# A change to a kernel

A Trainium2 kernel in raw Bass. Each change is traced through the code before it is run; then its result is given, and at the end why.

## The inputs

From the reference program:

~~~python
kernel_name = 'mk_decoder_postln_d1_seqx_r2_85cf12'
~~~

The reference program's inputs, by name, type and shape:

~~~text
x: float32 [8, 512, 512]
ctx_1024: float32 [8, 512, 512]
L0_attn_w_attn: float32 [1024, 512]
L0_attn_b_attn: float32 [1024]
L0_attn_w_k2: float32 [512, 512]
L0_attn_b_k2: float32 [512]
L0_attn_w_proj: float32 [512, 512]
L0_attn_b_proj: float32 [512]
L0_xattn_Wv: float32 [32, 32]
L0_xattn_Wk: float32 [32, 32]
L0_xattn_Wq: float32 [32, 32]
L0_xattn_Wo: float32 [512, 512]
L0_xattn_bo: float32 [512]
L0_ffn_gate_w: float32 [512, 8]
L0_ffn_w0: float32 [512, 512]
L0_ffn_b0: float32 [512]
L0_ffn_w1: float32 [512, 512]
L0_ffn_b1: float32 [512]
~~~

## The kernel

This version passes the check below. Parts that the changes do not touch are left out, as marked.

~~~python
from contextlib import ExitStack
import numpy as np
import concourse.bass as bass
from concourse import mybir
F32 = mybir.dt.float32
F32R = mybir.dt.float32r
BF16 = mybir.dt.bfloat16
ALU = mybir.AluOpType
ACT = mybir.ActivationFunctionType
AX = mybir.AxisListType.X
BATCH, SEQ, DIM, HEADS, EXPERTS = 8, 512, 512, 16, 8
P = 128
HEAD_DIM = DIM // HEADS
TILES = SEQ // P
GROUPS = DIM // P
PER = P // HEAD_DIM
NG = BATCH * GROUPS
STEPS = GROUPS * TILES
SCALE_SELF = float(HEAD_DIM) ** -0.5
SCALE_CROSS = float(DIM) ** -0.5
LEAK = 0.02
# ... lines 22 to 27 stand in the diff
        self.sem, self.count = sem, 0
class Program:
    ENGINES = ("tensor", "vector", "scalar", "gpsimd", "sync")
    def __init__(self, nc, ctx):
        self.nc, self.ctx = nc, ctx
        self.queue = {e: [] for e in self.ENGINES}
        self.waited = {e: {} for e in self.ENGINES}
    def flag(self, name):
        return Flag(self.ctx.enter_context(self.nc.semaphore(name)))
    def put(self, engine, build, waits=(), flag=None, by=1):
        seen, need = self.waited[engine], {}
        for w in waits:
            if w is not None and seen.get(w[0], 0) < w[1]:
                need[w[0]] = max(need.get(w[0], 0), w[1])
        seen.update(need)
        self.queue[engine].append((list(need.items()), build, flag, by))
        if flag is None:
            return None
        flag.count += by
        return (flag, flag.count)
    def emit(self, engine, eng):
        for need, build, flag, by in self.queue[engine]:
# ... lines 50 to 57 left out
        prog = Program(nc, sems)
# ... lines 59 to 71 left out
class Shared:
    def __init__(self, nc, ctx, prog):
        def sb(name, shape, dt=F32):
            return ctx.enter_context(nc.sbuf_tensor(name, shape, dt))
        self.bank = [ctx.enter_context(nc.psum_tensor(f"bank{i}", [P, 512], F32)) for i in range(8)]
        self.bank_read = [None] * 8
# ... lines 78 to 80 left out
        self.ones = sb("ones", [P, HEAD_DIM])
        self.prog, self.pool_last = prog, None
        self.wall = []
        self.stores = []
        names = ("scores", "scores_t", "pv", "dense", "small_t")
        self.pe = {n: prog.flag(f"pe_{n}") for n in names}
        self.dve = {n: prog.flag(f"dve_{n}") for n in ("max", "split", "norm", "ln", "misc", "ffn")}
        self.act = {n: prog.flag(f"act_{n}") for n in ("exp", "evac", "misc", "ln")}
        self.pool = {n: prog.flag(f"pool_{n}") for n in ("mask", "const", "add")}
        const = self.pool["const"]
        on_pool(self, lambda e: e.memset(self.ident[:, :], 0.0), [], const)
        on_pool(self, lambda e: e.memset(self.identb[:, :], 0.0), [], const)
        on_pool(self, lambda e: e.memset(self.future[:, :], 0.0), [], const)
        on_pool(self, lambda e: e.memset(self.ones[:, :], 1.0), [], const)
        for m in (self.ident, self.identb):
            on_pool(self, lambda e, m=m: e.affine_select(
                out=m[:, :], in_=m[:, :], compare_op=ALU.not_equal, fill=1.0, base=0,
                pattern=[[-1, P]], channel_multiplier=1), [], const)
        self.const = on_pool(self, lambda e: e.affine_select(
            out=self.future[:, :], in_=self.future[:, :], compare_op=ALU.is_ge, fill=NEG, base=0,
            pattern=[[-1, P]], channel_multiplier=1), [], const)
# ... lines 102 to 109 left out
def chain(*gens):
    for gen in gens:
        yield from gen
def part(gen, ns):
    done = 0
    for cost in gen:
        yield cost
        done += cost
        if done >= ns:
            return
# ... lines 120 to 123 left out
    sh.pool_last = sh.prog.put("gpsimd", build, waits=[*waits, sh.pool_last], flag=flag)
    return sh.pool_last
def split(prog, engine_hi, hi, lo, x, waits, flag, act_flag=None):
    if engine_hi == "scalar":
        got = prog.put("scalar", lambda e: e.activation(hi, x, ACT.Copy), waits=waits, flag=act_flag)
    else:
        got = prog.put("vector", lambda e: e.tensor_copy(hi, x), waits=waits, flag=flag)
    return prog.put("vector", lambda e: e.tensor_tensor(lo, x, hi.bitcast(F32), ALU.subtract),
                    waits=[*waits, got], flag=flag)
class Banks:
    def __init__(self, *numbers):
        self.idle = list(numbers)
    def turn(self):
        self.idle.append(self.idle.pop(0))
        return self.idle[-1]
    def hold(self):
        return self.idle.pop(0)
    def release(self, bank):
        self.idle.append(bank)
BANDS = (slice(0, 3, 2), slice(1, 3, 1), slice(0, 4, 3))
class Stacks:
    def __init__(self, nc, ctx, prog, name, operands, ring):
        self.prog, self.ring = prog, ring
        self.tile = [ctx.enter_context(nc.sbuf_tensor(f"{name}{r}", [P, operands, PER, SEQ], F32R))
                     for r in range(ring)]
        self.landed = [[prog.flag(f"{name}_landed{r}_{j}") for j in range(PER)] for r in range(ring)]
        self.shift_landed = [prog.flag(f"{name}_shift_landed{r}") for r in range(ring)]
        self.ready = {}
# ... lines 152 to 154 left out
    def load(self, group, stage, staged):
        slot = group % self.ring
        dst = self.tile[slot]
        h = HEAD_DIM
        for j in range(PER):
            rows = slice(h * j, h * j + h)
            for band, operands in enumerate(BANDS):
                src = stage[rows, operands, :]
                out = dst[h * band:h * band + h, :, j, :].bitcast(F32)
                self.ready[(group, j)] = self.prog.put(
                    "sync", lambda e, src=src, out=out: e.dma_start(out, src),
                    waits=[staged, self.read[slot]], flag=self.landed[slot][j], by=16)
        return [self.ready[(group, j)] for j in range(PER)]
def softmax_attention(sh, prog, stacks, group, kt, causal, scale, ptiles, p_free, p_ready):
    slot = group % stacks.ring
    first = kt * P if causal else 0
    q0 = min(first, SEQ - 256)
    ptile = ptiles[(group * TILES + kt) % (LAG + 1)]
    for j in range(PER):
        b = 2 + sh.st_next
        sh.st_next ^= 1
        bank = sh.bank[b]
        kq = stacks.tile[slot]
        done = prog.put("tensor", lambda e, bank=bank, j=j: e.matmul(
            bank[:, 0:SEQ - q0], kq[0:98, 1, j, kt * P:kt * P + P], kq[0:98, 0, j, q0:SEQ],
            start=True, stop=True),
            waits=[stacks.ready[(group, j)], sh.shift_ready[group], sh.bank_read[b]], flag=sh.pe["scores_t"])
        if kt == TILES - 1 and j == PER - 1:
            stacks.read[slot] = done
        got = prog.put("scalar", lambda e, bank=bank, j=j: e.activation(
            ptile[:, j, 0:SEQ - first], bank[:, first - q0:SEQ - q0], ACT.Exp, scale=scale),
            waits=[done, *p_free, *sh.wall], flag=sh.act["exp"])
        sh.bank_read[b] = got
        if j < PER - 1:
            yield (SEQ - q0) / 2.4
    if causal:
        got = on_pool(sh, lambda e: e.affine_select(
            out=ptile[:, :, 0:P], in_=ptile[:, :, 0:P], compare_op=ALU.is_ge, fill=0.0, base=0,
            pattern=[[0, PER], [1, P]], channel_multiplier=-1), [got], sh.pool["mask"])
    p_ready[(group, kt)] = got
    yield (SEQ - q0) / 2.4
    if kt > 0:
        add_weights(sh, group, kt, causal, ptiles, got)
def add_weights(sh, group, kt, causal, ptiles, ready):
    new = ptiles[(group * TILES + kt) % (LAG + 1)]
    first = kt * P if causal else 0
# ... lines 201 to 207 stand in the diff
    first = kt * P if causal else 0
    for j in range(PER):
        rows = slice(HEAD_DIM * j, HEAD_DIM * j + HEAD_DIM)
        got = prog.put("tensor", lambda e, j=j, rows=rows: e.matmul(
            sh.bank[out_bank][rows, first:SEQ], v(j), ptile[:, j, 0:SEQ - first],
            start=(kt == 0), stop=(kt == TILES - 1), skip_group_check=True),
            waits=[ready, v_ready, sh.bank_read[out_bank] if kt == 0 else None], flag=flag)
    return got
def head_max(sh, prog, stacks, group, j, causal):
    slot, m = group % stacks.ring, sh.negmax[group % 2]
    kq = stacks.tile[slot]
    for qt in range(TILES):
        b = sh.sm_next
        sh.sm_next ^= 1
        bank = sh.bank[b]
        keys = P * (qt + 1) if causal else SEQ
        done = prog.put("tensor", lambda e, bank=bank, qt=qt, keys=keys: e.matmul(
            bank[:, 0:max(keys, 256)], kq[0:96, 0, j, qt * P:qt * P + P], kq[0:96, 1, j, 0:max(keys, 256)],
            start=True, stop=not causal, skip_group_check=True),
            waits=[stacks.ready[(group, j)], sh.bank_read[b]], flag=sh.pe["scores"])
        if causal:
            done = prog.put("tensor", lambda e, bank=bank, qt=qt: e.matmul(
                bank[:, qt * P:qt * P + P], sh.identb[:, :], sh.future[:, :],
                start=False, stop=True, skip_group_check=True),
                waits=[sh.const], flag=sh.pe["scores"])
        col = j * TILES + qt
        got = prog.put("vector", lambda e, bank=bank, keys=keys, col=col: e.reduce_max(
            m[:, col:col + 1], bank[:, 0:keys], AX, negate=True),
            waits=[done, sh.negmax_read[group % 2]], flag=sh.dve["max"])
        sh.bank_read[b] = got
        yield max(keys, 256) / 2.4 + (60 if causal else 0)
    sh.maxed[group] = got
def shift_rows(sh, prog, stacks, group, maxed, bank):
    m, hl, slot = sh.negmax[group % 2], sh.shift[group % 2], group % stacks.ring
    n = PER * TILES
    done = prog.put("tensor", lambda e: e.transpose(sh.bank[bank][0:n, 0:P], m[:, :], sh.ident[:, :]),
                    waits=[maxed, sh.const, sh.bank_read[bank]], flag=sh.pe["small_t"])
    sh.negmax_read[group % 2] = done
    x = sh.bank[bank][0:n, 0:P]
    free = sh.shift_free[group % 2]
    hi = prog.put("scalar", lambda e: e.activation(hl[:, 0, :].bitcast(F32R), x, ACT.Copy),
                  waits=[done, free], flag=sh.act["misc"])
    lo = prog.put("vector", lambda e: e.tensor_tensor(hl[:, 1, :].bitcast(F32R), x, hl[:, 0, :], ALU.subtract),
                  waits=[hi, free], flag=sh.dve["misc"])
    sh.bank_read[bank] = lo
    for part in range(2):
        row = stacks.tile[slot][96 + part:97 + part, 0, :, :].rearrange("p j (t q) -> p (j t) q", q=P)
        got = prog.put("sync", lambda e, row=row, part=part: e.dma_start(row.bitcast(F32), hl[:, part, :]),
# ... lines 256 to 275 stand in the diff
    def transposed(bank, wait):
        for k in range(TILES):
            done = prog.put("tensor", lambda e, k=k: e.transpose(
                sh.bank[bank][:, k * P:k * P + P], total[:, k * P:k * P + P], sh.ident[:, :]),
                waits=[wait, sh.bank_read[bank]], flag=sh.pe["small_t"])
        return done
    bank = dense.turn()
    done = transposed(bank, ready[1])
    inv = prog.put("vector", lambda e: e.reciprocal(
        inverse[:, :], sh.bank[bank][:, :].rearrange("p (a r) -> p a r", r=HEAD_DIM)[:, :, 0]),
        waits=[done, norm["last"]], flag=sh.dve["norm"])
    sh.bank_read[bank] = inv
    wide = prog.put("vector", lambda e: e.tensor_copy(
        total[:, :].rearrange("p (a r) -> p a r", r=HEAD_DIM),
        inverse[:, :].unsqueeze(2).to_broadcast([P, TILES * PER, HEAD_DIM])), waits=[inv, done], flag=sh.dve["norm"])
    yield TILES * 53
    bank2 = dense.turn()
    done = transposed(bank2, wide)
    norm["last"] = sh.bank_read[bank2] = prog.put("vector", lambda e: e.tensor_tensor(
        out, sh.bank[bank2][:, :], raw[:, :], ALU.mult),
        waits=[done, ready[0], out_free], flag=sh.dve["norm"])
    yield TILES * 53
def open_softmax(nc, ctx, prog, sh, stacks, name):
    sb = lambda n, shape: ctx.enter_context(nc.sbuf_tensor(f"{name}_{n}", shape, F32))
# ... lines 300 to 305 stand in the diff
               "inverse": sb("inverse", [P, TILES * PER]), "last": None}
    sh.maxed = {}
    for r in range(stacks.ring):
        got = on_pool(sh, lambda e, r=r: e.memset(stacks.tile[r][96:128, 1, :, :].bitcast(F32), 1.0),
                      sh.wall, sh.pool["const"])
    return got
class LayerNorm:
    def __init__(self, nc, ctx, sh, prog, name):
        sb = lambda n, s: ctx.enter_context(nc.sbuf_tensor(f"{name}_{n}", s, F32))
        self.sh, self.prog = sh, prog
        self.stats, self.mv = sb("stats", [P, TILES, 6]), sb("mv", [P, TILES, 2])
        self.rstd, self.shift, self.power = sb("rstd", [P, TILES]), sb("shift", [P, TILES]), sb("power", [P, TILES])
        self.power_ready = on_pool(sh, lambda e: e.memset(self.power[:, :], -0.5), sh.wall, sh.pool["const"])
        self.applied = None
    def statistics(self, k, r, ready):
        put, flag = self.prog.put, self.sh.dve["ln"]
        g = put("vector", lambda e: e.bn_stats(self.stats[:, k, :], r), waits=[ready, self.applied, *self.sh.wall],
                flag=flag)
        self.last = put("vector", lambda e: e.bn_aggr(self.mv[:, k, :], self.stats[:, k, :]), waits=[g], flag=flag)
    def scales(self):
        put, flag = self.prog.put, self.sh.dve["ln"]
# ... lines 327 to 330 left out
        self.ready = put("vector", lambda e: e.scalar_tensor_tensor(
            out=self.shift[:, :], in0=self.mv[:, :, 0], scalar=-1.0, in1=self.rstd[:, :],
            op0=ALU.mult, op1=ALU.mult), waits=[g], flag=flag)
    def apply(self, k, out, r, waits=()):
        self.applied = self.prog.put("scalar", lambda e: e.activation(
            out, r, ACT.Identity, bias=self.shift[:, k:k + 1], scale=self.rstd[:, k:k + 1]),
            waits=[self.ready, *waits], flag=self.sh.act["ln"])
        return self.applied
def matmul3(prog, out, pairs, waits, flag, start=True, stop=True):
    passes = [(a[x], b[y]) for a, b in pairs for x, y in ((0, 0), (1, 0), (0, 1))]
    for i, (a, b) in enumerate(passes):
        got = prog.put("tensor", lambda e, a=a, b=b, i=i: e.matmul(
            out, a, b, start=start and i == 0, stop=stop and i == len(passes) - 1),
            waits=waits, flag=flag if i == len(passes) - 1 else None)
        if i % 3 == 2 and i < len(passes) - 1:
            yield 3 * SEQ / 2.4
    return got
def load_split_weights(prog, sh, raw, raw_flags, jobs, free):
    got = {}
    for i, (key, hi, lo, src) in enumerate(jobs):
# ... lines 351 to 353 left out
        landed = prog.put("sync", lambda e, tile=tile, src=src: e.dma_start(tile, src),
                          waits=[free[r], *sh.wall], flag=raw_flags[r], by=16)
        got[key] = split(prog, "vector", hi, lo, tile, [landed, *sh.wall], sh.dve["split"])
        free[r] = got[key]
    return got, free
def self_softmax_phase(nc, ctx, prog, sh, t):
    sb = lambda name, shape, dt=F32: ctx.enter_context(nc.sbuf_tensor(name, shape, dt))
    put = prog.put
# ... lines 362 to 368 left out
    stage = [sb(f"stage{i}", [P, 4, SEQ]) for i in range(2)]
    memory = sb("memory", [P, 4, SEQ])
    stacks = Stacks(nc, ctx, prog, "qk", 2, 3)
    pt = [sb(f"pt{i}", [P, PER, SEQ]) for i in range(LAG + 1)]
    v = [sb(f"v{i}", [P, TILES, P]) for i in range(2)]
    v_landed = [prog.flag(f"v_landed{i}") for i in range(2)]
    y_ar = [sb(f"y_ar{i}", [P, SEQ]) for i in range(2)]
    y_stored = [prog.flag(f"y_stored{i}") for i in range(2)]
# ... lines 377 to 383 stand in the diff
    bias_ready = put("vector", lambda e: e.tensor_scalar(bias[:, 2 * GROUPS:], bias[:, 2 * GROUPS:], kscale, None,
                                                         ALU.mult), waits=[landed], flag=sh.dve["misc"])
    jobs = [((w, c), w_hi[:, c, w * DIM:(w + 1) * DIM], w_lo[:, c, w * DIM:(w + 1) * DIM],
             t["w_k2_t"][c * P:c * P + P, :] if w == K2 else t["w_attn_t"][c * P:c * P + P, w * DIM:(w + 1) * DIM])
            for w in (Q, K, K2) for c in range(GROUPS)]
    xt_ready, xt_landed, xt_free = {}, {}, [None, None]
    def fetch_xt(b, c):
        xt_landed[c] = put("sync", lambda e: e.dma_start(raw[c][:, :], t["x_t"][b, c * P:c * P + P, :]),
# ... lines 392 to 402 left out
    def project(g, which):
        b, h = divmod(g, GROUPS)
        bank, st = dense.hold(), stage[g % 2]
# ... lines 406 to 408 left out
        done = yield from matmul3(prog, sh.bank[bank][:, :], pairs,
                                  [w_ready[(which, GROUPS - 1)], xt_ready[b], sh.bank_read[bank]], sh.pe["dense"])
        if which == K2 and h == GROUPS - 1:
            xt_free[b % 2] = done
        column = bias[:, which * GROUPS + h:which * GROUPS + h + 1]
        q_hi, q_lo, k_hi, k_lo = (memory[:, i, :] for i in range(4))
        if which == K2:
            th = put("scalar", lambda e: e.activation(k_lo, sh.bank[bank][:, :], ACT.Tanh, bias=column, scale=kscale),
# ... lines 417 to 422 stand in the diff
                out=k_lo.bitcast(F32R), in0=k_lo, scalar=1.0, in1=k_hi, op0=ALU.add, op1=ALU.subtract),
                waits=[hi], flag=sh.dve["split"])
            memory_free[0] = put("sync", lambda e: e.dma_start(t["memory"][b, h], memory[:, :, :]), waits=[staged],
                                 flag=memory_stored, by=16)
            yield 3 * SEQ / 2.4
            return
        hi, lo = st[:, 2 * which, :], st[:, 2 * which + 1, :]
        x = put("scalar", lambda e: e.activation(lo, sh.bank[bank][:, :], ACT.Identity, bias=column),
# ... lines 431 to 436 stand in the diff
                waits=[x, memory_free[0]], flag=sh.dve["misc"])
            split(prog, "vector", q_hi.bitcast(F32R), q_lo.bitcast(F32R), q_lo, [got], sh.dve["split"])
        staged = split(prog, "vector", hi.bitcast(F32R), lo.bitcast(F32R), lo, [x], sh.dve["split"])
        if which == K:
            stage_free[g % 2] = stacks.load(g, st, staged)
        yield 3 * SEQ / 2.4
    v_ready, v_free = {}, [None, None]
    def load_v(g):
        b, h = divmod(g, GROUPS)
        src = t["x"][b].rearrange("(k p) d -> p k d", p=P)[:, :, h * P:h * P + P]
        v_ready[g] = put("sync", lambda e: e.dma_start(v[g % 2][:, :, :], src), waits=[v_free[g % 2]],
                         flag=v_landed[g % 2], by=16)
    p_free, p_ready = [()] * (LAG + 1), {}
    y_free = [None, None]
    y_raw_ready = {}
    def sums(g, kt):
        u = (g * TILES + kt) % (LAG + 1)
# ... lines 454 to 467 stand in the diff
        y_free[g % 2] = put("sync", lambda e: e.dma_start(t["y_ar"][b, h * P:h * P + P, :], y_ar[g % 2][:, :]),
                            waits=[sh.norm["last"]], flag=y_stored[g % 2], by=16)
# ... lines 470 to 475 stand in the diff
    projections = chain(*(project(g, which) for g in range(NG) for which in (Q, K, K2)))
    quarter = 3 * 3 * GROUPS * (SEQ / 2.4) / TILES
    run(part(projections, 10 * quarter))
    load_v(0)
    load_v(1)
    for n in range(LEAD):
        run(maxima(*divmod(n, PER)))
    pending = []
    for g in range(NG):
        for kt in range(TILES):
            u = (g * TILES + kt) % (LAG + 1)
            ahead = g * TILES + kt + LEAD
            b, step = g // GROUPS, g % GROUPS * TILES + kt
            if b + 1 < BATCH:
                if step < GROUPS:
                    fetch_xt(b + 1, step)
                if 2 <= step < 2 + GROUPS:
                    split_xt(b + 1, step - 2)
            if kt == LAG and 1 <= g and g + 1 < NG:
# ... lines 495 to 512 stand in the diff
                                      *stacks.flags(), *raw_landed, *v_landed) if f.count] + tail
def self_memory_phase(nc, ctx, prog, sh, t):
    sb = lambda name, shape, dt=F32: ctx.enter_context(nc.sbuf_tensor(name, shape, dt))
    put = prog.put
    wp = sb("wproj", [P, GROUPS, DIM])
    bproj = sb("bproj", [P, DIM])
    RING = 3
    stack = [sb(f"ma{r}", [P, 2, PER, SEQ], F32R) for r in range(RING)]
    stack_landed = [prog.flag(f"ma_landed{r}") for r in range(RING)]
    mt = [sb(f"mt{i}", [P, PER, SEQ]) for i in range(LAG + 1)]
# ... lines 523 to 533 left out
    Y2, dense = 4, Banks(5, 6, 7)
    wall = sh.wall
    put("sync", lambda e: e.dma_start(bproj[:, :], t["b_proj"].partition_broadcast(P)), waits=wall, flag=small, by=16)
    small_ready = put("sync", lambda e: e.dma_start(
        wp[:, :, :], t["w_proj_t"].rearrange("(c p) n -> p c n", p=P)), flag=small, by=16)
    for i in range(2):
        xs_zero = on_pool(sh, lambda e, i=i: e.memset(xs[i][:, :, :], 0.0), wall, sh.pool["const"])
    stack_ready, stack_read = {}, [None] * RING
    def load_stack(g):
        b, h = divmod(g, GROUPS)
        r = g % RING
        src = t["memory"][b, h].rearrange("(j p) o q -> p o j q", p=HEAD_DIM)
        for band, operands in enumerate(BANDS):
            rows = slice(HEAD_DIM * band, HEAD_DIM * band + HEAD_DIM)
            for o in range(2):
                one = range(4)[operands][o]
                stack_ready[g] = put("sync", lambda e, rows=rows, o=o, one=one: e.dma_start(
                    stack[r][rows, o, :, :].bitcast(F32), src[:, one, :, :]),
                    waits=[stack_read[r], *wall], flag=stack_landed[r], by=16)
    y_ready, y_free, xs_ready, xs_free = {}, [None] * 3, {}, [None] * 2
    def load_y(g):
        b, h = divmod(g, GROUPS)
        ry = g % 3
        y_ready[g] = put("sync", lambda e: e.dma_start(y_ar[ry][:, :], t["y_ar"][b, h * P:h * P + P, :]),
                         waits=[y_free[ry], *wall], flag=y_landed[ry], by=16)
        r = g % 2
        cols = slice(h * P, h * P + P)
# ... lines 561 to 567 left out
    def values(g):
        bank = dense.turn()
# ... lines 570 to 573 left out
        e_ready[g] = put("vector", lambda e: e.tensor_tensor(
            ev[g % 2][:, :, :].rearrange("p k d -> p (k d)"), xs[g % 2][:, :, :].rearrange("p k d -> p (k d)"),
            sh.bank[bank][:, :], ALU.subtract),
            waits=[done, xs_ready[g], e_free[g % 2], *wall], flag=sh.dve["misc"])
        sh.bank_read[bank] = xs_free[g % 2] = e_ready[g]
        yield TILES * 53
    m_ready, m_free = {}, [None] * (LAG + 1)
    st_next = [0]
    def memory_scores(g, kt):
        u, first = (g * TILES + kt) % (LAG + 1), kt * P
        q0 = min(first, SEQ - 256)
        kq = stack[g % RING]
        for j in range(PER):
            b = st_next[0]
            st_next[0] = (b + 1) % 4
            done = put("tensor", lambda e, b=b, j=j: e.matmul(
                sh.bank[b][:, 0:SEQ - q0], kq[0:96, 1, j, first:first + P], kq[0:96, 0, j, q0:SEQ],
                start=True, stop=True),
                waits=[stack_ready[g], sh.bank_read[b]], flag=sh.pe["scores_t"])
            got = put("scalar", lambda e, b=b, j=j: e.activation(
                mt[u][:, j, 0:SEQ - first], sh.bank[b][:, first - q0:SEQ - q0], ACT.Copy, scale=0.5 * SCALE_SELF),
                waits=[done, m_free[u], *wall], flag=sh.act["exp"])
            sh.bank_read[b] = got
            if j < PER - 1:
                yield (SEQ - q0) / 2.4
        if kt == TILES - 1:
            stack_read[g % RING] = done
        m_ready[(g, kt)] = on_pool(sh, lambda e: e.affine_select(
            out=mt[u][:, :, 0:P], in_=mt[u][:, :, 0:P], compare_op=ALU.is_ge, fill=0.0, base=-1,
            pattern=[[0, PER], [1, P]], channel_multiplier=-1), [got], sh.pool["mask"])
        yield (SEQ - q0) / 2.4
    ysum_ready, ysum_free = {}, [None] * 2
    def memory_sums(g, kt):
        b, h = divmod(g, GROUPS)
        u = (g * TILES + kt) % (LAG + 1)
        got = weighted_sum(sh, prog, mt[u], m_ready[(g, kt)],
                           lambda j: ev[g % 2][:, kt, HEAD_DIM * j:HEAD_DIM * j + HEAD_DIM],
                           e_ready[g], kt, True, Y2, sh.pe["pv"])
        m_free[u] = got
        yield PER * (SEQ - kt * P) / 2.4
# ... lines 614 to 616 left out
        n = put("vector", lambda e: e.tensor_tensor(y[b % 2][:, h, :], sh.bank[Y2][:, :], y_ar[g % 3][:, :], ALU.add),
                waits=[got, y_ready[g], ysum_free[b % 2], *wall], flag=sh.dve["norm"])
        sh.bank_read[Y2] = y_free[g % 3] = ysum_ready[b] = n
    xr_free = [None]
    def fetch_residual(b):
        xr_ready[0] = put("sync", lambda e: e.dma_start(xr[:, :, :], t["x"][b].rearrange("(k p) d -> p k d", p=P)),
                          waits=[xr_free[0], *wall], flag=xr_landed, by=16)
    def project_out(b, k):
        bank = dense.hold()
        x = xr[:, k, :]
        for c in range(GROUPS):
            done = put("tensor", lambda e, c=c: e.matmul(
                sh.bank[bank][:, :], y[b % 2][:, c, k * P:k * P + P], wp[:, c, :],
                start=(c == 0), stop=(c == GROUPS - 1)),
                waits=[ysum_ready[b], small_ready, sh.bank_read[bank]], flag=sh.pe["dense"])
            if c < GROUPS - 1:
                yield 4 * SEQ / 2.4
        if k == TILES - 1:
            ysum_free[b % 2] = done
        got = put("vector", lambda e: e.scalar_tensor_tensor(
            out=x, in0=bproj[:, :], scalar=2.0, in1=x, op0=ALU.mult, op1=ALU.add),
            waits=[xr_ready[0], small_ready], flag=sh.dve["misc"])
        got = put("vector", lambda e: e.tensor_tensor(x, sh.bank[bank][:, :], x, ALU.add),
                  waits=[done, got], flag=sh.dve["misc"])
        sh.bank_read[bank] = got
        dense.release(bank)
        ln.statistics(k, x, got)
        yield 4 * SEQ / 2.4
# ... lines 645 to 650 stand in the diff
        xr_free[0] = put("sync", lambda e: e.dma_start(t["x1"][b].rearrange("(k p) d -> p k d", p=P), xr[:, :, :]),
                         waits=[got], flag=x1_stored, by=16)
    load_y(0)
    load_stack(0)
    load_stack(1)
    run(values(0))
    pending = []
    for g in range(NG):
        b, h = divmod(g, GROUPS)
        for kt in range(TILES):
            if kt == 0 and g + 1 < NG:
                load_y(g + 1)
            if kt == 0 and g + 2 < NG:
# ... lines 664 to 668 left out
            weave(
                (memory_scores(g, kt), 700),
                (memory_sums(*pending.pop(0)) if len(pending) == LAG else None, 900),
                (values(g + 1) if kt == 3 and g + 1 < NG else None, 200),
                (part(outputs, 3400 / 2) if step > 1 and b > 0 else None, 3400 / 2),
            )
            pending.append((g, kt))
    for job in pending:
# ... lines 677 to 680 left out
    sh.wall = [(f, f.count) for f in (*sh.pe.values(), *sh.dve.values(), *sh.act.values(), *sh.pool.values(),
                                      *stack_landed, *y_landed, *xs_landed, xr_landed, x1_stored,
                                      small) if f.count]
def cross_phase(nc, ctx, prog, sh, t):
    sb = lambda name, shape, dt=F32: ctx.enter_context(nc.sbuf_tensor(name, shape, dt))
    put = prog.put
    wall = sh.wall
# ... lines 688 to 698 left out
    pt = [sb(f"cpt{i}", [P, PER, SEQ]) for i in range(LAG + 1)]
# ... lines 700 to 708 left out
    tanh = [sb(f"tanh{i}", [P, DIM]) for i in range(2)]
    lt = sb("logits_t", [EXPERTS, SEQ])
    lg = sb("logits", [P, TILES, EXPERTS])
    gs = {n: sb(f"gate_{n}", [P, TILES]) for n in ("max", "sum", "rest", "keep0", "keep1", "w0", "w1")}
    ge = sb("gate_exp", [P, TILES, EXPERTS])
    gb = sb("gate_beats", [P, TILES, EXPERTS])
    ln2 = LayerNorm(nc, ctx, sh, prog, "ln2")
    ln3 = LayerNorm(nc, ctx, sh, prog, "ln3")
    out_stored = prog.flag("out_stored")
# ... lines 718 to 724 stand in the diff
            d = slice(HEAD_DIM * j, HEAD_DIM * j + HEAD_DIM)
            put("sync", lambda e, i=i, d=d, name=name: e.dma_start(fold[d, i, d], t[name]),
                waits=[zero, *wall], flag=small, by=16)
    put("sync", lambda e: e.dma_start(bo[:, :], t["bo"].partition_broadcast(P)), flag=small, by=16)
    put("sync", lambda e: e.dma_start(be[:, 0, :], t["b0"].partition_broadcast(P)), flag=small, by=16)
    put("sync", lambda e: e.dma_start(be[:, 1, :], t["b1"].partition_broadcast(P)), flag=small, by=16)
    small_ready = put("sync", lambda e: e.dma_start(
        gate_raw[:, :, :], t["gate_w"].rearrange("(c p) n -> p c n", p=P)), flag=small, by=16)
    bank = dense.turn()
    done = put("tensor", lambda e, bank=bank: e.matmul(sh.bank[bank][:, 0:P], fold[:, 0, :], fold[:, 1, :],
                                                       start=True, stop=True),
               waits=[small_ready, *wall], flag=sh.pe["dense"])
    a_ready = split(prog, "vector", a_hi[:, :], a_lo[:, :], sh.bank[bank][:, 0:P], [done, *wall], sh.dve["split"])
    sh.bank_read[bank] = a_ready
    raw_free = [None, None]
    for c in range(GROUPS):
        bank, r = dense.turn(), c % 2
        landed = put("sync", lambda e, r=r, c=c: e.dma_start(raw[r], t["wo_t"][c * P:c * P + P, :]),
                     waits=[raw_free[r], *wall], flag=raw_landed[r], by=16)
        done = put("tensor", lambda e, bank=bank, r=r: e.matmul(sh.bank[bank][:, :], fold[:, 2, :], raw[r],
                                                                start=True, stop=True),
                   waits=[small_ready, landed, sh.bank_read[bank]], flag=sh.pe["dense"])
        raw_free[r] = done
        wo_ready = put("vector", lambda e, bank=bank, c=c: e.tensor_copy(wo[:, c, :], sh.bank[bank][:, :]),
                       waits=[done], flag=sh.dve["misc"])
        sh.bank_read[bank] = wo_ready
    gate_ready = split(prog, "vector", gate_hi[:, :, :], gate_lo[:, :, :], gate_raw[:, :, :], [small_ready],
                       sh.dve["split"])
    def load_expert(i, c):
        r = c % 2
        landed = put("sync", lambda e: e.dma_start(raw[r], t[f"w{i}_t"][c * P:c * P + P, :]),
                     waits=[raw_free[r], *wall], flag=raw_landed[r], by=16)
# ... lines 757 to 760 left out
    def load_x1(b):
        x1_ready[b] = put("sync", lambda e: e.dma_start(
            x1[b % 2][:, :, :], t["x1"][b].rearrange("(k p) d -> p k d", p=P)),
            waits=[x1_free[b % 2], *wall], flag=x1_landed[b % 2], by=16)
    stage_free, x1t_free, keys_here = [()], [None], {}
    v_ready, v_free = {}, [None, None]
    def fetch_keys(g):
        b, h = divmod(g, GROUPS)
        keys_here[g] = put("sync", lambda e: e.dma_start(stage[:, 3, :], t["ctx_t"][b, h * P:h * P + P, :]),
                           waits=[*stage_free[0], *wall], flag=k_landed, by=16)
    def load_values(g):
        b, h = divmod(g, GROUPS)
        src = t["ctx"][b].rearrange("(k p) d -> p k d", p=P)[:, :, h * P:h * P + P]
        v_ready[g] = put("sync", lambda e: e.dma_start(v[g % 2][:, :, :], src), waits=[v_free[g % 2], *wall],
                         flag=v_landed[g % 2], by=16)
    def queries(g):
        b, h = divmod(g, GROUPS)
        bank = dense.turn()
# ... lines 779 to 783 left out
        got = put("scalar", lambda e: e.activation(x1t[:, 0, :], sh.bank[bank][:, :], ACT.Copy),
                  waits=[done, x1t_free[0], *wall], flag=sh.act["evac"])
        got = put("vector", lambda e: e.tensor_tensor(x1t[:, 1, :], sh.bank[bank][:, :],
                                                      x1t[:, 0, :].bitcast(F32), ALU.subtract),
                  waits=[got, x1t_free[0]], flag=sh.dve["split"])
        sh.bank_read[bank] = got
        yield 450
        bank2 = dense.turn()
        done = yield from matmul3(prog, sh.bank[bank2][:, :], [((a_hi[:, :], a_lo[:, :]), (x1t[:, 0, :], x1t[:, 1, :]))],
                       [a_ready, got, sh.bank_read[bank2]], sh.pe["dense"])
# ... lines 794 to 796 left out
        hi = put("scalar", lambda e: e.activation(q_hi.bitcast(F32R), sh.bank[bank2][:, :], ACT.Copy),
# ... lines 798 to 800 left out
        sh.bank_read[bank2] = staged
        stage_free[0] = stacks.load(g, stage, staged)
        yield 3 * SEQ / 2.4
    p_free, p_ready = [()] * (LAG + 1), {}
    y_ready, y_free, y_raw_ready = {}, [None], {}
    def sums(g, kt):
        u = (g * TILES + kt) % (LAG + 1)
        rows = weighted_sum(sh, prog, pt[u], p_ready[(g, kt)],
                            lambda j: v[g % 2][:, kt, HEAD_DIM * j:HEAD_DIM * j + HEAD_DIM],
                            v_ready[g], kt, False, Y, sh.pe["pv"])
        p_free[u] = (rows, sh.add_done[(g, max(kt, 1))])
        if kt == TILES - 1:
            v_free[g % 2] = rows
            y_raw_ready[g] = evacuate(sh, prog, sh.norm["raw"], Y, rows)
        yield 4 * SEQ / 2.4
    def outputs(g):
        b, h = divmod(g, GROUPS)
        yield from normalise(sh, prog, sh.norm, dense, y[:, h, :], (y_raw_ready[g], sh.total_ready[g]), y_free[0])
        y_ready[b] = sh.norm["last"]
# ... lines 820 to 825 stand in the diff
    def project_out(b, k):
        bank = dense.hold()
        x = x1[b % 2][:, k, :]
        biased = on_pool(sh, lambda e: e.tensor_tensor(x, x, bo[:, :], ALU.add), [small_ready, x1_used[b]],
                         sh.pool["mask"])
        for c in range(GROUPS):
            done = put("tensor", lambda e, c=c: e.matmul(
                sh.bank[bank][:, :], y[:, c, k * P:k * P + P], wo[:, c, :],
                start=(c == 0), stop=(c == GROUPS - 1)),
                waits=[y_ready[b], wo_ready, sh.bank_read[bank]], flag=sh.pe["dense"])
            if c < GROUPS - 1:
                yield 4 * SEQ / 2.4
        if k == TILES - 1:
            y_free[0] = done
        got = put("vector", lambda e: e.tensor_tensor(x, sh.bank[bank][:, :], x, ALU.add),
                  waits=[done, biased], flag=sh.dve["misc"])
        sh.bank_read[bank] = got
        dense.release(bank)
        ln2.statistics(k, x, got)
        yield 4 * SEQ / 2.4
# ... lines 846 to 851 stand in the diff
        x2_ready[b] = x1_free[b % 2] = got
    def transpose_x2(b, c):
        bank = dense.turn()
        for k in range(TILES):
            done = put("tensor", lambda e, k=k: e.transpose(
                sh.bank[bank][:, k * P:k * P + P], x2[:, k, c * P:c * P + P], sh.ident[:, :]),
                waits=[x2_ready[b], sh.bank_read[bank]], flag=sh.pe["small_t"])
        hi = put("scalar", lambda e: e.activation(x2t_hi[:, c, :], sh.bank[bank][:, :], ACT.Copy),
                 waits=[done, x2t_free[0], *wall], flag=sh.act["evac"])
# ... lines 861 to 863 left out
        sh.bank_read[bank] = x2t_ready[b]
        yield TILES * 53
    gates_ready = {}
    gate_last, gate_used = [None], [None]
    def gates(b):
        bank = dense.hold()
        pairs = [((gate_hi[:, c, :], gate_lo[:, c, :]), (x2t_hi[:, c, :], x2t_lo[:, c, :])) for c in range(GROUPS)]
        done = yield from matmul3(prog, sh.bank[bank][0:EXPERTS, :], pairs, [gate_ready, x2t_ready[b], sh.bank_read[bank]],
                       sh.pe["dense"])
        got = put("scalar", lambda e: e.activation(lt[:, :], sh.bank[bank][0:EXPERTS, :], ACT.Copy),
# ... lines 874 to 879 stand in the diff
                sh.bank[bank2][:, k * EXPERTS:(k + 1) * EXPERTS], lt[:, k * P:k * P + P],
                sh.ident[0:EXPERTS, 0:EXPERTS]),
                waits=[got, sh.bank_read[bank2]], flag=sh.pe["small_t"])
        dv = lambda f, *w: put("vector", f, waits=w, flag=sh.dve["ffn"])
        g = dv(lambda e: e.tensor_copy(lg[:, :, :].rearrange("p k x -> p (k x)"),
                                       sh.bank[bank2][:, 0:TILES * EXPERTS]), done, gate_used[0])
        sh.bank_read[bank2] = g
        col = lambda n: gs[n][:, :]
# ... lines 888 to 894 stand in the diff
        g = dv(lambda e: e.tensor_tensor(col("keep0"), lg[:, :, 0], col("rest"), ALU.is_ge), g)
        g = dv(lambda e: e.tensor_tensor(gb[:, :, :], lg[:, :, :], wide(lg[:, :, 1]), ALU.is_gt), g)
        g = dv(lambda e: e.tensor_tensor(gb[:, :, 0], lg[:, :, 0], lg[:, :, 1], ALU.is_ge), g)
        g = dv(lambda e: e.reduce_sum(col("rest"), gb[:, :, :], AX), g)
        g = dv(lambda e: e.tensor_scalar(col("keep1"), col("rest"), 1.0, 0.5, ALU.is_equal, ALU.mult), g)
        g = dv(lambda e: e.tensor_scalar(col("keep0"), col("keep0"), 0.5, None, ALU.mult), g)
        for i in (0, 1):
            g = dv(lambda e, i=i: e.tensor_tensor(col(f"w{i}"), ge[:, :, i], col("sum"), ALU.mult), g)
            g = dv(lambda e, i=i: e.tensor_tensor(col(f"w{i}"), col(f"w{i}"), col(f"keep{i}"), ALU.mult), g)
        gates_ready[b] = gate_last[0] = g
        yield 3 * SEQ / 2.4
    z_free, tanh_free = [None], [None, None]
    def expert(b, k, i):
        bank = dense.hold()
        pairs = [((x2t_hi[:, c, k * P:k * P + P], x2t_lo[:, c, k * P:k * P + P]),
                  (e_hi[:, i, c, :], e_lo[:, i, c, :])) for c in range(GROUPS)]
        done = yield from matmul3(prog, sh.bank[bank][:, :], pairs, [exp_ready, x2t_ready[b], sh.bank_read[bank]], sh.pe["dense"])
        if k == TILES - 1 and i == 1:
            x2t_free[0] = done
        z, r = zt[:, :], i
        g = put("vector", lambda e: e.tensor_tensor(z, sh.bank[bank][:, :], be[:, i, :], ALU.add),
# ... lines 916 to 926 stand in the diff
        gate_used[0] = g
        tanh_free[r] = g = on_pool(sh, lambda e: e.tensor_tensor(x2[:, k, :], x2[:, k, :], tanh[r][:, :], ALU.add),
                                   [g, x2t_ready[b]], sh.pool["mask"])
        yield 3 * SEQ / 2.4
        if i == 1:
# ... lines 932 to 943 stand in the diff
            projected[b] = chain(*(project_out(b, k) for k in range(TILES)))
# ... lines 945 to 953 stand in the diff
    for g in range(2):
        load_values(g)
        fetch_keys(g)
        run(queries(g))
    fetch_keys(2)
    for n in range(LEAD):
        run(maxima(*divmod(n, PER)))
    pending = []
    for g in range(NG):
        b, h = divmod(g, GROUPS)
        for kt in range(TILES):
            step, ahead = h * TILES + kt, g * TILES + kt + LEAD
            u = (g * TILES + kt) % (LAG + 1)
            if b == 0 and h < 2:
                exp_ready = x2_free[0] = load_expert(h, kt)
            if kt == LAG and g >= 1 and g + 1 < NG:
                load_values(g + 1)
            if kt == 1 and g + 3 < NG:
                fetch_keys(g + 3)
            if step == 7 and b + 1 < BATCH:
# ... lines 974 to 980 stand in the diff
                after(b - 1, step) if b > 0 else (None, 0),
# ... lines 982 to 993 stand in the diff
            after(b, 4)
            run(projected[b])
        run(fed[b])
    sh.stores = [(out_stored, out_stored.count)]
SCRATCH = {"y_ar": [BATCH, DIM, SEQ], "memory": [BATCH, GROUPS, P, 4, SEQ], "x1": [BATCH, SEQ, DIM]}
def kernel(x, ctx_1024, L0_attn_w_attn, L0_attn_b_attn, L0_attn_w_k2, L0_attn_b_k2, L0_attn_w_proj,
           L0_attn_b_proj, L0_xattn_Wv, L0_xattn_Wk, L0_xattn_Wq, L0_xattn_Wo, L0_xattn_bo,
           L0_ffn_gate_w, L0_ffn_w0, L0_ffn_b0, L0_ffn_w1, L0_ffn_b1):
# ... lines 1002 to 1005 left out
    def columns(bias):
        return c(np.asarray(bias).reshape(-1, P).T)
    x, ctx_1024 = np.asarray(x), np.asarray(ctx_1024)
    arrays = {
        "x": c(x), "x_t": c(x.transpose(0, 2, 1)),
        "ctx": c(ctx_1024), "ctx_t": c(ctx_1024.transpose(0, 2, 1)),
        "w_attn_t": c(np.asarray(L0_attn_w_attn).T), "b_attn": columns(L0_attn_b_attn),
        "w_k2_t": c(np.asarray(L0_attn_w_k2).T), "b_k2": columns(L0_attn_b_k2),
# ... lines 1014 to 1028 left out
~~~

## The check

Each version is built for the chip and then run in the instruction-level simulator with its race detector on. The run must end, and the outputs must be finite and agree with the reference within bounds. A version can fail by a data race, a semaphore race, a deadlock, NaN or inf, wrong values, a read of memory that it has not written, or a refusal by the build. The simulator fills memory that was never written with NaN and refuses most reads of bytes that still belong to an earlier tile. The race detector takes semaphore waits and drains, with what follows from them, as order. Queue order serves between TensorE's matmuls and transposes, except in the row-tile case below; on another engine it does not order a compute instruction's write after an earlier compute instruction's read, whatever the distance. It also counts as data races, when nothing orders them, two engines on one PSUM bank and 32-partition quadrant, reads included; two matmuls from different row tiles of one tiling mode into one bank and quadrant; and two Pool instructions in which different Q7 cores both read or both write the same 16 partitions, the cores being counted from each operand's start partition. A wait on an engine's compute instruction covers its earlier compute instructions. Most reads of SBUF or PSUM bytes last written under another tensor's name are refused, padding included.

## Change 1, to the kernel above

~~~diff
--- before.py
+++ after.py
@@ -22,6 +22,7 @@
 EPS = 1e-5
 NEG = -1.0e30
 LEAD = 5
+PAUSE = 400
 LAG = 2
 class Flag:
     def __init__(self, sem):
@@ -201,7 +202,11 @@
     out = sh.added[:, :, first:SEQ]
     old, waits = out, [ready]
     if kt == 1:
-        old, waits = ptiles[group * TILES % (LAG + 1)][:, :, first:SEQ], [ready, sh.added_read, *sh.wall]
+        start = ptiles[group * TILES % (LAG + 1)]
+        old, waits = start[:, :, first:SEQ], [ready, sh.added_read, *sh.wall]
+        if causal:
+            sh.copied = sh.prog.put("scalar", lambda e: e.activation(
+                sh.added[:, :, 0:P], start[:, :, 0:P], ACT.Copy), waits=waits, flag=sh.act["misc"])
     sh.add_done[(group, kt)] = on_pool(sh, lambda e: e.tensor_tensor(out, old, new[:, :, 0:SEQ - first], ALU.add),
                                        waits, sh.pool["add"])
 def weighted_sum(sh, prog, ptile, ready, v, v_ready, kt, causal, out_bank, flag):
@@ -256,20 +261,16 @@
                        waits=[hi, lo, stacks.read[slot]], flag=stacks.shift_landed[slot], by=16)
     sh.shift_free[group % 2] = got
     sh.shift_ready[group] = got
-def row_sums(sh, prog, weights, ready, columns, bank):
-    for j in range(PER):
-        rows = slice(HEAD_DIM * j, HEAD_DIM * j + HEAD_DIM)
-        got = prog.put("tensor", lambda e, j=j, rows=rows: e.matmul(
-            sh.bank[bank][rows, columns], sh.ones[:, :], weights[:, j, columns], start=True, stop=True,
-            skip_group_check=True), waits=[ready, sh.const, sh.bank_read[bank]], flag=sh.pe["pv"])
-    return got
 def evacuate(sh, prog, tile, bank, ready):
     sh.bank_read[bank] = prog.put("scalar", lambda e: e.activation(tile[:, :], sh.bank[bank][:, :], ACT.Copy),
                                   waits=[ready, sh.norm["last"]], flag=sh.act["misc"])
     return sh.bank_read[bank]
-def total_sums(sh, prog, group, causal, bank):
-    columns = slice(P, SEQ) if causal else slice(0, SEQ)
-    sh.added_read = row_sums(sh, prog, sh.added, sh.add_done[(group, TILES - 1)], columns, bank)
+def total_sums(sh, prog, group, bank):
+    for j in range(PER):
+        rows = slice(HEAD_DIM * j, HEAD_DIM * j + HEAD_DIM)
+        sh.added_read = prog.put("tensor", lambda e, j=j, rows=rows: e.matmul(
+            sh.bank[bank][rows, :], sh.ones[:, :], sh.added[:, j, :], start=True, stop=True, skip_group_check=True),
+            waits=[sh.add_done[(group, TILES - 1)], sh.copied, sh.const, sh.bank_read[bank]], flag=sh.pe["pv"])
     sh.total_ready[group] = evacuate(sh, prog, sh.norm["total"], bank, sh.added_read)
 def normalise(sh, prog, norm, dense, out, ready, out_free):
     raw, total, inverse = norm["raw"], norm["total"], norm["inverse"]
@@ -300,6 +301,7 @@
     sh.negmax = [sb(f"negmax{i}", [P, PER * TILES]) for i in range(2)]
     sh.shift = [sb(f"shift{i}", [PER * TILES, 2, P]) for i in range(2)]
     sh.added, sh.added_read, sh.add_done, sh.total_ready = sb("added", [P, PER, SEQ]), None, {}, {}
+    sh.copied = None
     sh.negmax_read, sh.shift_free, sh.shift_ready = [None] * 2, [None] * 2, {}
     sh.sm_next = sh.st_next = 0
     sh.norm = {"raw": sb("y_raw", [P, SEQ]), "total": sb("row_sum", [P, SEQ]),
@@ -377,7 +379,7 @@
     memory_stored = prog.flag("memory_stored")
     bias_landed = prog.flag("bqk_landed")
     ones_ready = open_softmax(nc, ctx, prog, sh, stacks, "self")
-    Y, L, dense = 4, 5, Banks(6, 7)
+    Y, dense = 4, Banks(5, 6, 7)
     put("sync", lambda e: e.dma_start(bias[:, 0:2 * GROUPS], t["b_attn"]), flag=bias_landed, by=16)
     landed = put("sync", lambda e: e.dma_start(bias[:, 2 * GROUPS:], t["b_k2"]), flag=bias_landed, by=16)
     kscale = 0.5 * LEAK * SCALE_SELF
@@ -417,6 +419,7 @@
                      waits=[done, bias_ready, memory_free[0]], flag=sh.act["evac"])
             sh.bank_read[bank] = th
             dense.release(bank)
+            yield PAUSE
             hi = put("vector", lambda e: e.tensor_scalar(k_hi.bitcast(F32R), k_lo, 1.0, None, ALU.add),
                      waits=[th], flag=sh.dve["split"])
             staged = put("vector", lambda e: e.scalar_tensor_tensor(
@@ -431,6 +434,7 @@
                 waits=[done, bias_ready, *stage_free[g % 2]], flag=sh.act["evac"])
         sh.bank_read[bank] = x
         dense.release(bank)
+        yield PAUSE
         if which == Q:
             got = put("vector", lambda e: e.scalar_tensor_tensor(
                 out=q_lo, in0=lo, scalar=LEAK, in1=lo, op0=ALU.mult, op1=ALU.min),
@@ -454,14 +458,11 @@
         rows = weighted_sum(sh, prog, pt[u], p_ready[(g, kt)],
                             lambda j: v[g % 2][:, kt, HEAD_DIM * j:HEAD_DIM * j + HEAD_DIM],
                             v_ready[g], kt, True, Y, sh.pe["pv"])
-        if kt == 0:
-            yield 4 * SEQ / 2.4
-            rows = row_sums(sh, prog, pt[u], p_ready[(g, kt)], slice(0, P), L)
-        p_free[u] = (rows, sh.add_done[(g, max(kt, 1))])
+        p_free[u] = (rows, sh.add_done[(g, max(kt, 1))], sh.copied)
         if kt == TILES - 1:
             v_free[g % 2] = rows
             y_raw_ready[g] = evacuate(sh, prog, sh.norm["raw"], Y, rows)
-        yield 4 * (SEQ - kt * P) / 2.4 if kt else 4 * P / 2.4
+        yield 4 * (SEQ - kt * P) / 2.4
     def outputs(g):
         b, h = divmod(g, GROUPS)
         yield from normalise(sh, prog, sh.norm, dense, y_ar[g % 2][:, :], (y_raw_ready[g], sh.total_ready[g]), y_free[g % 2])
@@ -470,6 +471,7 @@
     def maxima(g, j):
         yield from head_max(sh, prog, stacks, g, j, True)
         if j == PER - 1:
+            yield PAUSE
             shift_rows(sh, prog, stacks, g, sh.maxed[g], dense.turn())
             yield 53
     put("tensor", lambda e: e.nop(), waits=[ones_ready])
@@ -495,18 +497,18 @@
                 load_v(g + 1)
             weave(
                 (softmax_attention(sh, prog, stacks, g, kt, True, SCALE_SELF, pt, p_free[u], p_ready), 700),
-                (sums(*pending.pop(0)) if len(pending) == LAG else None, 1800),
+                (sums(*pending.pop(0)) if len(pending) == LAG else None, 900),
                 (part(normal, 225) if kt >= 2 and g > 0 else None, 225),
                 (maxima(*divmod(ahead, PER)) if ahead < NG * PER else None, 900),
                 (part(projections, quarter), quarter),
             )
             if kt == 0 and g > 0:
-                total_sums(sh, prog, g - 1, True, L)
+                total_sums(sh, prog, g - 1, dense.turn())
                 normal = outputs(g - 1)
             pending.append((g, kt))
     for job in pending:
         run(sums(*job))
-    total_sums(sh, prog, NG - 1, True, L)
+    total_sums(sh, prog, NG - 1, dense.turn())
     run(outputs(NG - 1))
     tail = [*y_free, memory_free[0]]
     sh.wall = [(f, f.count) for f in (*sh.pe.values(), *sh.dve.values(), *sh.act.values(), *sh.pool.values(),
@@ -645,6 +647,7 @@
         if k < TILES - 1:
             return
         ln.scales()
+        yield 2 * PAUSE
         for i in range(TILES):
             got = ln.apply(i, xr[:, i, :], xr[:, i, :])
             yield 1
@@ -718,7 +721,7 @@
     small = prog.flag("c_small_landed")
     k_landed = prog.flag("c_keys_landed")
     ones_ready = open_softmax(nc, ctx, prog, sh, stacks, "cross")
-    Y, L, dense = 4, 5, Banks(6, 7)
+    Y, dense = 4, Banks(5, 6, 7)
     zero = on_pool(sh, lambda e: e.memset(fold[:, :, :], 0.0), wall, sh.pool["const"])
     for i, name in enumerate(("wq", "wk", "wv")):
         for j in range(PER):
@@ -820,6 +823,7 @@
     def maxima(g, j):
         yield from head_max(sh, prog, stacks, g, j, False)
         if j == PER - 1:
+            yield PAUSE
             shift_rows(sh, prog, stacks, g, sh.maxed[g], dense.turn())
             yield 53
     x2_ready, x2_free, x2t_ready, x2t_free = {}, [None], {}, [None]
@@ -846,6 +850,7 @@
         if k < TILES - 1:
             return
         ln2.scales()
+        yield 2 * PAUSE
         for i in range(TILES):
             got = ln2.apply(i, x2[:, i, :], x1[b % 2][:, i, :], [x2_free[0]])
             yield 1
@@ -874,6 +879,7 @@
                   waits=[done, gate_last[0], *wall], flag=sh.act["evac"])
         sh.bank_read[bank] = got
         dense.release(bank)
+        yield 2 * PAUSE
         bank2 = dense.turn()
         for k in range(TILES):
             done = put("tensor", lambda e, k=k: e.transpose(
@@ -888,7 +894,9 @@
         wide = lambda ap, n=EXPERTS: ap.unsqueeze(2).to_broadcast([P, TILES, n])
         g = dv(lambda e: e.reduce_max(col("max"), lg[:, :, :], AX), g)
         g = dv(lambda e: e.tensor_tensor(ge[:, :, :], lg[:, :, :], wide(col("max")), ALU.subtract), g)
+        yield 2 * PAUSE
         x = put("scalar", lambda e: e.activation(ge[:, :, :], ge[:, :, :], ACT.Exp), waits=[g], flag=sh.act["misc"])
+        yield 2 * PAUSE
         g = dv(lambda e: e.reduce_sum(col("rest"), ge[:, :, :], AX), x)
         g = dv(lambda e: e.reciprocal(col("sum"), col("rest")), g)
         g = dv(lambda e: e.reduce_max(col("rest"), lg[:, :, 1:EXPERTS], AX), g)
@@ -916,11 +924,14 @@
                 waits=[done, small_ready, z_free[0]], flag=sh.dve["ffn"])
         sh.bank_read[bank] = g
         dense.release(bank)
+        yield PAUSE
         a = put("scalar", lambda e: e.activation(tanh[r][:, :], z, ACT.Tanh, scale=0.5), waits=[g, tanh_free[r]],
                 flag=sh.act["evac"])
+        yield 2 * PAUSE
         g = put("vector", lambda e: e.scalar_tensor_tensor(out=tanh[r][:, :], in0=tanh[r][:, :], scalar=1.0, in1=z,
                                                            op0=ALU.add, op1=ALU.mult), waits=[a], flag=sh.dve["ffn"])
         z_free[0] = g
+        yield 2 * PAUSE
         w = gs[f"w{i}"][:, k:k + 1]
         g = put("scalar", lambda e: e.activation(tanh[r][:, :], tanh[r][:, :], ACT.Copy, scale=w),
                 waits=[g, gates_ready[b]], flag=sh.act["evac"])
@@ -932,12 +943,14 @@
             ln3.statistics(k, x2[:, k, :], g)
         if i == 1 and k == TILES - 1:
             ln3.scales()
+            yield 2 * PAUSE
             for n in range(TILES):
                 got = ln3.apply(n, x2[:, n, :], x2[:, n, :])
                 yield 1
             x2_free[0] = put("sync", lambda e: e.dma_start(t["out"][b].rearrange("(k p) d -> p k d", p=P), x2[:, :, :]),
                              waits=[got], flag=out_stored, by=16)
     zt = sb("z", [P, DIM])
+    PROJECT_PART, FEED_PART = 5000, 3200
     projected, fed = {}, {}
     def after(b, step):
         if step == 4:
@@ -945,9 +958,9 @@
             fed[b] = chain(*(transpose_x2(b, c) for c in range(GROUPS)), gates(b),
                            *(expert(b, k, i) for k in range(TILES) for i in (0, 1)))
         if 4 <= step <= 6:
-            return part(projected[b], 4600), 4600
+            return part(projected[b], PROJECT_PART), PROJECT_PART
         if 8 <= step <= STEPS + 4:
-            return part(fed[b], 1950), 1950
+            return part(fed[b], FEED_PART), FEED_PART
         return None, 0
     load_x1(0)
     put("tensor", lambda e: e.nop(), waits=[ones_ready])
@@ -974,7 +987,7 @@
                 load_x1(b + 1)
             weave(
                 (softmax_attention(sh, prog, stacks, g, kt, False, SCALE_CROSS, pt, p_free[u], p_ready), 860),
-                (sums(*pending.pop(0)) if len(pending) == LAG else None, 1900),
+                (sums(*pending.pop(0)) if len(pending) == LAG else None, 950),
                 (maxima(*divmod(ahead, PER)) if ahead < NG * PER else None, 900),
                 (queries(g + 2) if kt == 0 and g + 2 < NG else None, 900),
                 (part(normal, 225) if kt >= 2 and g > 0 else None, 225),
@@ -982,12 +995,12 @@
                 after(b - 2, step + STEPS) if b > 1 else (None, 0),
             )
             if kt == 0 and g > 0:
-                total_sums(sh, prog, g - 1, False, L)
+                total_sums(sh, prog, g - 1, dense.turn())
                 normal = outputs(g - 1)
             pending.append((g, kt))
     for job in pending:
         run(sums(*job))
-    total_sums(sh, prog, NG - 1, False, L)
+    total_sums(sh, prog, NG - 1, dense.turn())
     run(outputs(NG - 1))
     for b in (BATCH - 2, BATCH - 1):
         if b == BATCH - 1:
~~~

### Trace

1. Hunks in order.
 - `PAUSE = 400`: a new pacing constant.
 - `add_weights`: a ScalarE copy of `start[:, :, 0:P]` into `sh.added[:, :, 0:P]` on `act["misc"]`.
 - `row_sums` is removed. `total_sums` now multiplies `sh.added[:, j, :]` over all 512 columns.
 - `open_softmax`: `sh.copied = None`.
 - Both softmax phases: `L` goes, and dense becomes banks 5, 6, 7.
 - `project`: a yield after the release.
 - `sums`: the kt 0 row sums go, and `p_free` gains `sh.copied`.
 - `maxima`: a yield before `shift_rows`.
 - Weave weights change, and `total_sums` takes `dense.turn()`.
 - Yields are added in both `project_out`, `gates`, `expert` and after `ln3.scales`. `PROJECT_PART` is 5000 and `FEED_PART` 3200.

2. Order of the copy. It waits on `ready`, the Pool mask of (g,1). The Pool chain through `sh.pool_last` puts that after the mask of (g,0), so `start` is complete. It also waits on `sh.added_read`, the last `total_sums` matmul of group g-1, which covers the overwrite. Pool writes columns 128..511 while ScalarE writes 0..127, so the ranges are disjoint. `total_sums` waits on both `add_done[(g, 3)]` and `sh.copied`. As ordering this closes.

3. Does `start` get overwritten early? For g=0, slot 0 is next written at step 3. `sums(0,0)` runs at step 2, after the copy of step 1 was queued, and stores `sh.copied` in `p_free[0]`. Step 3 reads that tuple. At g=1, kt=0 (step 4, slot 1) the copy is queued at step 5, and `sums(1,0)` runs at step 6. This closes at `p_free[u] = (rows, sh.add_done[(g, max(kt, 1))], sh.copied)`.

4. Banks. `total_sums` has no yield between the turn and `evacuate`, which sets `bank_read`. `normalise`, `shift_rows` and the second part of `gates` likewise have none before their reader. `queries` uses a turned bank in `matmul3`, but one pair gives three passes, and `i < len(passes) - 1` is false at i=2, so nothing yields. In the cross phase at most two holders exist (`project_out` and an expert), leaving one of three banks. New pauses in `project`, `gates` and `expert` come after `dense.release(bank)`. No bank conflict appears.

5. Self projections under the fixed budget. Each project now yields 640, 640, 640, 400, 640. The quarter is 1920. The initial part of 19200 takes 33 yields (19680), stopping inside Q of group 2. Then the parts take 4, 4, 4, 3 yields, which is 15 per four steps, exactly one group. K of group 2 loads at yield 40; totals are 37 after step 0 and 41 after step 1, while maxima for group 2 starts at step 3. K of group 3 is yield 55, reached at step 5, needed at step 7. Its load wants `stacks.read[0]`, set at step 3. Group 4 starts with yield 61 in step 7, and `split_xt(1, 3)` ran at step 5. In a middle batch the same four-step cycle repeats, and 33+480 exceeds the 480 yields wanted. Closed.

6. Does `fed[b]` finish in its 13 parts (steps 8..20)? For early batches an unfinished generator would be dropped. The costs are four of 212; gates 640×3, 800×3, 640; eight experts of 640×3, 400, 800, 800, 640; then 800 and four of 1. Parts stop at 3568, 3520, 3280 (expert 0 done), 3920, 3760, 3360, 3280, 3280, 3760, 3360, 3280, 3280. Part 13 then has 640+800+4 = 1444 and exhausts. The output store is queued at step 20. `x2` is next written by `ln2.apply` at step 6 of that batch, which waits on `x2_free[0]`. Closed.

7. `project_out` in cross: units of 853.33. Parts one and two take six each (5120), the third has 3413+804 = 4217 and exhausts below 5000. In the memory phase 14 parts of 1700 cover about 14457. Closed.

8. Deadlock: every new wait names a value returned by an earlier `put`, so with each queue in put order no cycle forms. Operands: ScalarE copies SBUF to SBUF in fp32; the 32×512 fp32 output fits one bank.

9. When are the new names evaluated? `put` only appends `build`; `emit` walks the queue later. In the old `total_sums`, `sh.added` was passed by value to `row_sums`, whose lambda used `weights`. `add_weights` also evaluates `out = sh.added[...]` at once. The new lambdas contain `sh.added[:, :, 0:P]` and `sh.added[:, j, :]`, read from the object when the lambda runs. `open_softmax` rebinds `sh.added` in the cross phase to `cross_added`. If emission comes after all phases, the self-phase copy and row sums address `cross_added`, while the self-phase Pool adds write `self_added`.

10. Is emission deferred that far? The calls to `emit` stand in lines left out. The printed evidence: one `prog = Program(nc, sems)`, phases that only fill queues, and `sh.wall`, which carries full counts of nearly every flag into the next phase's waits so that reused SBUF is safe. Such walls fit one stream emitted at the end. The old code binds every per-phase `sh` attribute eagerly (`m, hl, slot = ...`, `weights`, `tile`, `norm`), which also fits. The point is probable, not proved.

11. Consequence under deferral. At group 0 the ScalarE copy writes bytes 0..127 per head of `cross_added`, in space that self-phase tensors occupy. The first `total_sums` matmul then reads all 512 columns of `cross_added`. Columns 128..511 have no writer under that name before the cross phase. That read is of unwritten bytes or of another tensor's bytes, and it happens on every schedule. The stray copy may also race with the overlapping self tensor.

12. Weighing. Ordering, banks, budgets and ring reuse all close. The remaining fault is the late lookup of `sh.added` in step 9. It would first be met at group 0's totals as a read of memory not written under that name, with a race from the stray write second. If each phase were emitted before the next rebinds the name, the version would pass, its riskiest access being the full-width read of `added`, closed by the `sh.copied` wait. The forecast is a refused read, with real doubt because of the unseen emission lines.

Verdict before the run: it reads memory that it has not written, or goes out of bounds (chance of passing: 36 in 100).

### Result

The version failed with a data race.

~~~text
RaceCondition: Single-core race (core 0)
WRITE(self_added) without proper synchronization with prior op WRITE(cross_added) which is Activation instruction #18, but this WRITE is only synchronized with Activation instructions through #17.
Prior Instruction I-17847 : ACT Activation wait:S[pool_mask]>=2 out=[dt.float32@cross_added_set:[[2048, 128], [512, 4], [1, 128]]] in=[dt.float32@pt0_set:[[2048, 128], [512, 4], [1, 128]], 0, 1, 0] func=ActivationFunctionType.Copy  update:S[act_misc]++1
Current Instruction I-23142 :  PL TensorTensor wait:S[pool_mask]>=2 out=[dt.float32@self_added_set+128:[[2048, 128], [512, 4], [1, 384]]] in=[dt.float32@pt0_set+128:[[2048, 128], [512, 4], [1, 384]], dt.float32@pt1_set:[[2048, 128], [512, 4], [1, 384]]] op=AluOpType.add  update:S[pool_add]++1
~~~

## Trying a fix

Steps 9 and 11 found it: `sh.added` is looked up late. I-17847, the self-phase copy out of `pt0`, writes `cross_added`, overlapping what I-23142 writes at `self_added+128`; the message calls the copy Activation #18. Both deferred lambdas, the copy and the `total_sums` matmul, need the tensor bound at queueing.

~~~diff
--- before.py
+++ after.py
@@ -200,5 +200,6 @@
     new = ptiles[(group * TILES + kt) % (LAG + 1)]
     first = kt * P if causal else 0
-    out = sh.added[:, :, first:SEQ]
+    added = sh.added
+    out = added[:, :, first:SEQ]
     old, waits = out, [ready]
     if kt == 1:
@@ -207,5 +208,5 @@
         if causal:
             sh.copied = sh.prog.put("scalar", lambda e: e.activation(
-                sh.added[:, :, 0:P], start[:, :, 0:P], ACT.Copy), waits=waits, flag=sh.act["misc"])
+                added[:, :, 0:P], start[:, :, 0:P], ACT.Copy), waits=waits, flag=sh.act["misc"])
     sh.add_done[(group, kt)] = on_pool(sh, lambda e: e.tensor_tensor(out, old, new[:, :, 0:SEQ - first], ALU.add),
                                        waits, sh.pool["add"])
@@ -267,8 +268,9 @@
     return sh.bank_read[bank]
 def total_sums(sh, prog, group, bank):
+    added = sh.added
     for j in range(PER):
         rows = slice(HEAD_DIM * j, HEAD_DIM * j + HEAD_DIM)
         sh.added_read = prog.put("tensor", lambda e, j=j, rows=rows: e.matmul(
-            sh.bank[bank][rows, :], sh.ones[:, :], sh.added[:, j, :], start=True, stop=True, skip_group_check=True),
+            sh.bank[bank][rows, :], sh.ones[:, :], added[:, j, :], start=True, stop=True, skip_group_check=True),
             waits=[sh.add_done[(group, TILES - 1)], sh.copied, sh.const, sh.bank_read[bank]], flag=sh.pe["pv"])
     sh.total_ready[group] = evacuate(sh, prog, sh.norm["total"], bank, sh.added_read)
~~~

Both lambdas now hold the tensor of their own phase. In the self phase ScalarE writes columns 0 to 127 and Pool 128 to 511 of the same tensor, and the matmul waits for both. No space, wait or bank use is added. The risk left is a second fault in the new yields or the three-bank rotation that the early race hid; the printed lines show none, but `weave` and some waits are left out. Chance of passing: 85 in 100.

The patched version passed the check.

The pass confirms that binding `added` when the instructions are queued cures the fault; the patched version was not run on a chip. It adds no wait and gives up nothing of the change. The two lambdas were mended together, so the run does not show that the matmul's line would have failed alone. Other lambdas also read `sh.bank`, `sh.ones` and `sh.ident` late, but no printed line rebinds those.

## Why change 1 failed

Two rules decide: Python looks up an attribute in a lambda when the lambda runs, and overlapping writes by two engines need an order between them. The first rests on `put` storing `build` and `open_softmax` rebinding `sh.added`; the second on the message. Before the change `row_sums` took the tensor as `weights`, which protected the matmul; the copy is new.

A chip would be harmed. Engines are unsynchronized without a semaphore (the Trainium skill, "Trainium Architecture — The Big Picture"), and whatever the timing, columns 0..127 of the self tensor get no copy while the self sums read the cross tensor.

The trace in hindsight. Steps 9 to 11 reached the mechanism, but step 11 ranked its results wrongly: "The stray copy may also race with the overlapping self tensor" came second, behind the matmul's read. That read waits on `sh.add_done[(group, TILES - 1)]` and `sh.copied`, so it cannot precede the copy and the first add. The printed waits put the two unordered writes at kt 1, both on the same mask; the race is met first. Step 12 repeats the wrong order when it says the fault would first be met at group 0's totals, and the verdict rests on that. No run shows whether the read would also be refused.

Step 2 assumed one tensor in "so the ranges are disjoint" without asking when `sh.added` is evaluated. Step 9 rightly named two tensors, but the trace did not go back to that conclusion. Step 11 also calls columns 0..127 "bytes"; in fp32 they are 512 bytes per head. Step 10 called late emission probable, and the message settles it: a self-phase copy carries the cross name. The `sh.wall` evidence there pointed to reused space, but only the message shows that `cross_added` overlaps `self_added`.

To carry over. When a build is deferred and a phase rebinds a shared attribute, check that every lambda that uses the attribute captures the tensor at `put` time. If one does not, follow its accesses in the order that the waits give: a stray write that overlaps an unordered access of another engine can be met before a later read of the wrong tensor.
